# A change to a kernel

A Trainium2 kernel in raw Bass for eight cores. Each change is traced through the code before it is run; then its result is given, and at the end why.

## The inputs

From the reference program:

~~~python
kernel_name = 'mk_adj_resnorm_d1_adj_r2_348090'
_drawn_inputs = setup_inputs
def setup_inputs(seed: int=0):
    np.random.seed(seed)
    _w = jnp.asarray
    def _rec_inputs():
        import jax
        import jax.numpy as jnp
        _gk = jax.random.key(seed)
        x = -9.806e-05 + 1 * jax.random.normal(jax.random.fold_in(_gk, 1), (8192, 128), jnp.float32)
        _w = (1.0 + jnp.arange(8192, dtype=jnp.float32)) ** (-0.5)
        _w = _w / _w.mean()
        _pij = jnp.clip(0.00195312 * _w[:, None] * _w[None, :], 0.0, 1.0)
        _a = jax.random.uniform(jax.random.fold_in(_gk, 2), (8192, 8192)) < _pij
        _a = jnp.logical_or(_a, jnp.eye(8192, dtype=bool))
        _af = _a.astype(jnp.float32)
        adj = _af
        return (x, adj)
    x, adj = _rec_inputs()
    def _L0_gnn_setup():
        import jax, jax.numpy as jnp
        import numpy as np
        N, F_IN, HEADS, F_OUT = (2048, 128, 4, 32)
        DENSITY = 0.05
        key = jax.random.key(seed)
        k_x, k_adj, k_w, k_as, k_ad, k_b = jax.random.split(key, 6)
        x = jax.random.normal(k_x, (N, F_IN), dtype=jnp.float32)
        adj = (jax.random.uniform(k_adj, (N, N)) < DENSITY).astype(jnp.float32)
        adj = jnp.maximum(adj, jnp.eye(N, dtype=jnp.float32))
        weight = jax.random.normal(k_w, (HEADS * F_OUT, F_IN), dtype=jnp.float32) * 0.1
        att_src = jax.random.normal(k_as, (1, HEADS, F_OUT), dtype=jnp.float32) * 0.1
        att_dst = jax.random.normal(k_ad, (1, HEADS, F_OUT), dtype=jnp.float32) * 0.1
        bias = jax.random.normal(k_b, (HEADS * F_OUT,), dtype=jnp.float32) * 0.1
        return {'x': x, 'adj_matrix': adj, 'weight': weight, 'att_src': att_src, 'att_dst': att_dst, 'bias': bias}
    _L0_gnn_all = _L0_gnn_setup()
    _L0_gnn_in = {k: v for k, v in _L0_gnn_all.items() if k in ('weight', 'att_src', 'att_dst', 'bias')}
    del _L0_gnn_all
    return {'x': x, 'adj': adj, 'L0_gnn_weight': _L0_gnn_in['weight'], 'L0_gnn_att_src': _L0_gnn_in['att_src'], 'L0_gnn_att_dst': _L0_gnn_in['att_dst'], 'L0_gnn_bias': _L0_gnn_in['bias']}
def setup_inputs(seed=0):
    import zlib
    import numpy as np
    out = dict(_drawn_inputs(seed))
    spreads = {}
    factors = {}
    for name, (base, spread) in spreads.items():
        noise = np.random.default_rng([zlib.crc32(name.encode()), seed]).standard_normal(out[name].shape)
        drawn = base * np.exp(spread * noise) if base else spread * noise
        out[name] = jnp.asarray(drawn.astype(out[name].dtype))
    for name, factor in factors.items():
        out[name] = (out[name] * factor).astype(out[name].dtype)
    return out
~~~

## The kernel

This version passes the check below.

~~~python
from contextlib import ExitStack
import numpy as np
import concourse.bass as bass
from concourse import mybir
ALU = mybir.AluOpType
ACT = mybir.ActivationFunctionType
AX = mybir.AxisListType
F32 = mybir.dt.float32
I32 = mybir.dt.int32
F16 = mybir.dt.float16
BF16 = mybir.dt.bfloat16
F8 = mybir.dt.float8e4
P = 128
NCORES = 8
STEEP = 2.0 ** 30
FEATURE_SCALE = 2.0 ** 15
LEAK = 0.2
EPS = 1e-5
RING = 8
ROUND = 1
CHUNK = 8
PIECE = 8
VALS = 3
EARLY_STEPS = 4
HIGH_LAG = 1
LOW_LAG = 2
PART = 2
LAST_BY_TILE = 4
CUT = 2.0 ** -6
GROUPS = ((0, 1), (1, 2), (2, 4), (4, 8))
PE_ORDER = "p0 d0 z d1 s0 s1 d2 s2 d3 s3 s4 s5 s6 p1 p2 s7 p3 t b p4 p5 p6 p7".split()
ACT_ORDER = "p0 d0 d1 d2 d3 c0 p1 c1 p2 p3 c2 e0 p4 p5 e1 h0 h1 q p6 p7 c3 e2 h2 h3 e3".split()
DVE_ORDER = ("l0 l1 z l2 t0 l3 f0 f1 l4 f2 f3 l5 l6 l7 f4 f5 c0 c1 f6 t1 k0 a k1 b c2 n0 g t2 r1 n1 w0 k2 f7 m0 w1 m1 x0 m2 x1 "
             "c3 n2 r2 t3 m3 k3 r3 x2 x3 w2 w3").split()
ROW_HEADS = (3, 2, 1, 0)
EARLY_ROUNDS = 4
AHEAD = 4
LEFT_OUT = 6
EARLY_LEFT = 3
BY_POOL = (2, 3)
ACT_HEADS = (2, 3, 2, 3, 2, 3, 2, 3)
FIRST_HEADS = (2, 2, 2, 2, 2, 2, 2, 2)
def gat_resnorm(nc, xT, x_own, adj, w_nat_in, w_t_in, att_src, att_dst, bias, out):
    K, N = xT.shape
    ND = x_own.shape[0]
    HEADS, FO = att_src.shape[1], att_src.shape[2]
    HF = HEADS * FO
    EXT = HF + 2 * HEADS
    NT, DT = N // P, ND // P
    NR, NCH, NPIECE = NT // ROUND, NT // CHUNK, 2 * NT // PIECE
    V = FO + 1
    HALF = 2 * V
    SPAN = 2 * HALF
    ROW = HEADS * V
    MERGED, LAST = HEADS - 1, HEADS - 1
    SHARED = MERGED * V
    FIRST_KIND = SHARED + HALF
    SECOND_KIND = FIRST_KIND + SHARED
    SUMS = SECOND_KIND + FIRST_KIND
    BANK = 512
    PER_BANK = BANK // EXT
    NH = ND // BANK
    NPART = DT // PART
    assert K == P and HF == P and ND == CHUNK * P and HEADS == 4 and SUMS <= BANK and DT == 8 and LEFT_OUT % PART == 0
    assert NCH == 8 and HEADS * NT <= 256 and EXT <= 136
    assert RING == NCH and NT % RING == 0 and ROUND == 1 and LAST_BY_TILE <= RING
    with ExitStack() as ctx:
        def sb(name, shape, dt=F32):
            return ctx.enter_context(nc.sbuf_tensor(name, shape, dt))
        def sem(name):
            return ctx.enter_context(nc.semaphore(name))
        ps = ctx.enter_context(nc.psum_tensor("ps", [P, DT, BANK], F32))
        feat = sb("feat", [P, NT, HEADS, SPAN], F16)
        x_cols = sb("x_cols", [P, NCH, ND])
        masks = sb("masks", [P, RING, HEADS, ND], F8)
        hs = sb("hs", [P, NT, EXT])
        d_rows = sb("d_rows", [P, HEADS, ND])
        val = sb("val", [P, VALS, PIECE * HF])
        s_all = sb("s_all", [P, NT, HEADS])
        wgt = sb("wgt", [P, 2, NT, HEADS])
        wgt_n = sb("wgt_n", [P, 2, NT, HEADS])
        w_s16 = sb("w_s16", [P, HEADS], BF16)
        w_abs = sb("w_abs", [P, HF + HEADS])
        x_max = sb("x_max", [P, NCH])
        size_w = sb("size_w", [P, HEADS])
        slack_w = sb("slack_w", [P, HEADS])
        ref_s = sb("ref_s", [P, HEADS])
        d_rel = sb("d_rel", [P, DT, HEADS])
        q_own = sb("q_own", [P, DT, HEADS + 1])
        part_max = sb("part_max", [P, HEADS + 1])
        row_max = sb("row_max", [HEADS + 1, 1])
        diag_max = sb("diag_max", [HEADS + 1, HEADS + 1])
        glob = sb("glob", [P, HEADS + 1])
        head_size = sb("head_size", [P, HEADS])
        inv_size = sb("inv_size", [P, HEADS])
        ident = sb("ident", [P, P])
        ones = sb("ones", [P, P])
        head_mask = sb("head_mask", [P, HEADS])
        w_nat = sb("w_nat", [P, K])
        att = sb("att", [P, 2])
        att_cols = sb("att_cols", [P, 8])
        w_ext = sb("w_ext", [P, EXT])
        w_rep = sb("w_rep", [P, HEADS, P])
        xb = sb("xb", [P, DT, HF])
        bias_rows = sb("bias_rows", [P, HF])
        inv_den = sb("inv_den", [P, DT, HEADS])
        stats = sb("stats", [P, DT, 6])
        mean_var = sb("mean_var", [P, DT, 2])
        var_eps = sb("var_eps", [P, DT])
        rstd = sb("rstd", [P, DT])
        minus_half = sb("minus_half", [P, DT])
        minus_mean = sb("minus_mean", [P, DT])
        shift = sb("shift", [P, DT])
        a_f8 = x_cols[:, :, :].bitcast(F8).rearrange("p c (j n) -> p (c j) n", n=ND)
        a_words = a_f8.bitcast(I32)
        m_words = masks[:, :, :, :].bitcast(I32)
        x16 = x_cols[:, :, :].bitcast(BF16).rearrange("p c (n k) -> p c n k", k=2)[:, :, :, 1]
        h_of = hs[:, :, 0:HF].rearrange("p t (h f) -> p t h f", h=HEADS)
        s_of = hs[:, :, HF:HF + HEADS]
        d_of = hs[:, 0:DT, HF + HEADS:EXT]
        wgt_s = w_rep[:, :, :].rearrange("p h (a b) -> p (h a b)", a=1).rearrange("p (k t h) -> p k t h", k=2, h=HEADS)
        hs_flat = hs[:, :, :].rearrange("p t k -> p (t k)")
        both_kinds = {True: ps[:, :, 0:2 * FIRST_KIND].rearrange("p t (q c) -> p t q c", q=2),
                      False: ps[:, :, 0:2 * ROW].rearrange("p t (q c) -> p t q c", q=2)}
        y = hs_flat[:, 0:DT * HF].rearrange("p (t k) -> p t k", t=DT)
        main_rows = hs_flat[:, DT * HF:DT * (HF + FIRST_KIND)].rearrange("p (t k) -> p t k", t=DT)
        main = main_rows.rearrange("p t (h v) -> p t h v", h=HEADS + 1)
        by_level = feat[:, :, :, :].rearrange("p t h (l k v) -> p t l k h v", l=2, k=2)
        by_kind = feat[:, :, :, :].rearrange("p t h (l k v) -> p l k t h v", l=2, k=2)
        rough = ps[:, 7, 0:HEADS * NT]
        att_psum = ps[:, 7, 0:2 * HEADS]
        w_sums = ps[:, 6, 0:HF + HEADS]
        max_rows = ps[0:HEADS + 1, 6, 0:P]
        max_all = ps[:, 6, P:P + HEADS + 1]
        w_in = sem("w_in")
        w_t_there = sem("w_t_there")
        first_half_in = sem("first_half_in")
        att_in = sem("att_in")
        x_in = [sem(f"x_in{c}") for c in range(NCH)]
        own_in = sem("own_in")
        consts = sem("consts")
        w_psum = sem("w_psum")
        w_ready = sem("w_ready")
        att_ready = sem("att_ready")
        rel_ready = sem("rel_ready")
        d_rel_ready = sem("d_rel_ready")
        q_ready = sem("q_ready")
        proj_psum = sem("proj_psum")
        hs_copied = sem("hs_copied")
        d_psum = sem("d_psum")
        d_copied = sem("d_copied")
        x_maxed = sem("x_maxed")
        rough_psum = sem("rough_psum")
        s_ready = sem("s_ready")
        prep = sem("prep")
        max_psum = sem("max_psum")
        exps = sem("exps")
        wgt_ready = sem("wgt_ready")
        val_ready = sem("val_ready")
        high_done = sem("high_done")
        rest_done = sem("rest_done")
        den_done = sem("den_done")
        den_step = sem("den_step")
        den_by_pool = sem("den_by_pool")
        adj_in = [sem(f"adj_in{r}") for r in range(RING // ROUND)]
        cmp_s = sem("cmp_s")
        cmp_v = sem("cmp_v")
        wanted_done = sem("wanted_done")
        masks_ready = sem("masks_ready")
        tile_used = sem("tile_used")
        sums_done = sem("sums_done")
        epi = sem("epi")
        xb_ready = sem("xb_ready")
        mv_ready = sem("mv_ready")
        rstd_step = sem("rstd_step")
        shift_ready = sem("shift_ready")
        norm_by_scalar = sem("norm_by_scalar")
        norm_by_vector = sem("norm_by_vector")
        stored = sem("stored")
        def group_of(jt):
            return next(g for g, (first, end) in enumerate(GROUPS) if first * CHUNK <= jt < end * CHUNK)
        def act_heads(i):
            return FIRST_HEADS[i] if i < len(FIRST_HEADS) else ACT_HEADS[i % len(ACT_HEADS)]
        def by_scalar(i):
            return sum(act_heads(j) > 0 for j in range(i + 1))
        def rows_needed(h):
            return (ROW_HEADS.index(h) + 1) * NH
        def part(k):
            return slice(k * PART, (k + 1) * PART)
        def piece(n):
            return slice(n // 2 * PIECE, (n // 2 + 1) * PIECE), n % 2, val[:, n % VALS, :].rearrange(
                "p (t h f) -> p t h f", t=PIECE, h=HEADS)
        def columns(tiles, level, kind):
            first = level * HALF + kind * V
            return feat[:, tiles, :, first:first + FO]
        def pieces_at(i):
            n = i // 4 + 2
            return (n,) if i >= 8 and i % 4 == 0 and n < NPIECE else ()
        block = ctx.enter_context(nc.Block())
        @block.sync
        def _(sp):
            sp.dma_start(w_nat[:, :], w_nat_in).then_inc(w_in, 16)
            half = CHUNK * P // 2
            sp.dma_start(x_cols[:, 0, 0:half], xT[:, 0:half]).then_inc(first_half_in, 16)
            sp.dma_start(x_cols[:, 0, half:2 * half], xT[:, half:2 * half]).then_inc(x_in[0], 16)
            for c in range(1, NCH):
                sp.dma_start(x_cols[:, c, :], xT[:, c * CHUNK * P:(c + 1) * CHUNK * P]).then_inc(x_in[c], 16)
            sp.wait_ge(tile_used, NT // 2)
            sp.dma_start(xb[:, :, :], x_own.rearrange("(t p) k -> p t k", p=P)).then_inc(own_in, 16)
            sp.dma_start(bias_rows[:, :], bias.rearrange("(a n) -> a n", a=1).to_broadcast([P, HF])).then_inc(own_in, 16)
            for k in range(NPART):
                if k < NPART - 1:
                    sp.wait_ge(norm_by_scalar, k + 1)
                else:
                    sp.wait_ge(norm_by_vector, 1)
                sp.dma_start(out[k * PART * P:(k + 1) * PART * P, :].rearrange("(t p) k -> p t k", p=P),
                             y[:, part(k), :]).then_inc(stored, 16)
            sp.wait_ge(stored, 16 * NPART)
        @block.gpsimd
        def _(gp):
            gp.memset(ident[:, :], 0.0).then_inc(consts, 1)
            gp.memset(head_mask[:, :], 0.0).then_inc(consts, 1)
            gp.memset(ones[:, :], 1.0).then_inc(consts, 1)
            gp.memset(minus_half[:, :], -0.5).then_inc(consts, 1)
            gp.wait_ge(consts, 4)
            gp.affine_select(out=head_mask[:, :], in_=head_mask[:, :], compare_op=ALU.is_gt, fill=1.0,
                             base=0, pattern=[[FO, HEADS]], channel_multiplier=-1).then_inc(consts, 1)
            gp.affine_select(out=ident[:, :], in_=ident[:, :], compare_op=ALU.not_equal, fill=1.0,
                             base=0, pattern=[[-1, P]], channel_multiplier=1).then_inc(consts, 1)
            gp.wait_ge(consts, 6)
            gp.affine_select(out=head_mask[:, :], in_=head_mask[:, :], compare_op=ALU.is_gt, fill=0.0,
                             base=FO, pattern=[[FO, HEADS]], channel_multiplier=-1).then_inc(consts, 1)
            def load_edges(r):
                slot = r * ROUND % RING
                if r < RING // ROUND:
                    c = slot // (RING // 2)
                    gp.wait_ge(proj_psum, c + 1)
                    gp.wait_ge(x_maxed, c + 1)
                    gp.wait_ge(rough_psum, c + 1)
                    if r == 0:
                        gp.wait_ge(d_psum, HEADS * NH)
                    if r >= AHEAD:
                        gp.wait_ge(adj_in[r - AHEAD], 16)
                else:
                    gp.wait_ge(tile_used, (r + 1) * ROUND - RING)
                gp.dma_start(a_f8[:, slot:slot + ROUND, :],
                             adj[r * ROUND * P:(r + 1) * ROUND * P, :].rearrange("(j p) n -> p j n", p=P)
                             ).then_inc(adj_in[slot // ROUND], 16)
            for r in range(RING // ROUND):
                load_edges(r)
            def denominators(k):
                g = BY_POOL[k]
                tiles = slice(GROUPS[g][0] * CHUNK, GROUPS[g][1] * CHUNK)
                last = by_kind[:, :, :, tiles, :, FO]
                gp.wait_ge(exps, g + 1)
                for kind in range(2):
                    op = gp.tensor_scalar(wgt_s[:, kind, tiles, :], wgt[:, kind, tiles, :], FEATURE_SCALE, 1.0, ALU.mult, ALU.mult)
                op.then_inc(den_step, 1)
                gp.wait_ge(den_step, 2 * k + 1)
                for kind in range(2):
                    op = gp.tensor_copy(last[:, 0, kind, :, :], wgt_s[:, kind, tiles, :])
                op.then_inc(den_step, 1)
                gp.wait_ge(den_step, 2 * k + 2)
                for kind in range(2):
                    op = gp.tensor_tensor(last[:, 1, kind, :, :], wgt_s[:, kind, tiles, :], last[:, 0, kind, :, :], ALU.subtract)
                op.then_inc(den_by_pool, 1)
            denominators(0)
            for r in range(RING // ROUND, NR):
                if r == RING // ROUND + 4:
                    denominators(1)
                load_edges(r)
            gp.wait_ge(masks_ready, NR)
            gp.wait_ge(own_in, 32)
            gp.tensor_tensor(xb[:, :, :], xb[:, :, :],
                             bias_rows[:, :].rearrange("p (a n) -> p a n", a=1).to_broadcast([P, DT, HF]),
                             ALU.add).then_inc(xb_ready, 1)
            for k in range(NPART):
                gp.wait_ge(mv_ready, k + 1)
                gp.tensor_scalar(minus_mean[:, part(k)], mean_var[:, part(k), 0], -1.0, 1.0, ALU.mult, ALU.mult)
                gp.tensor_scalar(var_eps[:, part(k)], mean_var[:, part(k), 1], EPS, 1.0, ALU.add, ALU.mult).then_inc(rstd_step, 1)
                gp.wait_ge(rstd_step, 2 * k + 1)
                gp.tensor_tensor(rstd[:, part(k)], var_eps[:, part(k)], minus_half[:, part(k)], ALU.pow).then_inc(rstd_step, 1)
                if k < NPART - 1:
                    gp.wait_ge(rstd_step, 2 * k + 2)
                    gp.tensor_tensor(shift[:, part(k)], minus_mean[:, part(k)], rstd[:, part(k)], ALU.mult).then_inc(shift_ready, 1)
        @block.tensor
        def _(pe):
            pe.wait_ge(w_in, 16)
            pe.wait_ge(att_ready, 1)
            pe.matmul(att_psum, w_nat[:, :], att_cols[:, :], start=True, stop=True).then_inc(w_psum, 1)
            pe.wait_ge(w_t_there, 16)
            pe.wait_ge(w_ready, 1)
            def sums_of_weights(_):
                pe.wait_ge(w_ready, 4)
                pe.matmul(w_sums, ones[:, :], w_abs[:, :], start=True, stop=True).then_inc(w_psum, 1)
            def rough_terms(c):
                pe.wait_ge(x_in[c], 16)
                if c == 0:
                    pe.wait_ge(w_ready, 3)
                for t in range(CHUNK):
                    place = (c * CHUNK + t) * HEADS
                    mm = pe.matmul(rough[:, place:place + HEADS], x16[:, c, t * P:(t + 1) * P], w_s16[:, :],
                                   start=True, stop=True)
                mm.then_inc(rough_psum, 1)
            def project(c):
                if c == 0:
                    pe.wait_ge(first_half_in, 16)
                else:
                    pe.wait_ge(x_in[c], 16)
                if c == 1:
                    pe.wait_ge(d_copied, HEADS * NH)
                if c >= 2:
                    pe.wait_ge(hs_copied, c - 1)
                for t in range(CHUNK):
                    if c == 0 and t == CHUNK // 2:
                        pe.wait_ge(x_in[c], 16)
                    bank, place = 3 * (c % 2) + t // PER_BANK, t % PER_BANK * EXT
                    mm = pe.matmul(ps[:, bank, place:place + EXT], x_cols[:, c, t * P:(t + 1) * P], w_ext[:, :],
                                   start=True, stop=True)
                mm.then_inc(proj_psum, 1)
            def destination_rows(k):
                if k == 0:
                    pe.wait_ge(w_ready, 3)
                for half in range(NH):
                    n = k * NH + half
                    if n >= 3:
                        pe.wait_ge(d_copied, n - 2)
                    pe.matmul(ps[:, 3 + n % 3, :], w_rep[:, ROW_HEADS[k], :], x_cols[:, 0, half * BANK:(half + 1) * BANK],
                              start=True, stop=True).then_inc(d_psum, 1)
            def turn_largest(_):
                pe.wait_ge(prep, 2)
                pe.transpose(max_rows, part_max[:, :], ident[:, :]).then_inc(max_psum, 1)
            def spread_largest(_):
                pe.wait_ge(prep, 4)
                pe.matmul(max_all, ones[0:HEADS + 1, :], diag_max[:, :], start=True, stop=True).then_inc(max_psum, 1)
            for what in PE_ORDER:
                {"s": rough_terms, "z": sums_of_weights, "p": project, "d": destination_rows, "t": turn_largest, "b": spread_largest}[what[0]](
                    int(what[1:] or 0))
            def products(jt, t):
                slot, nodes, own = jt % RING, slice(t * P, (t + 1) * P), t < LEFT_OUT
                merged = MERGED if own else HEADS
                for h in range(merged):
                    for level in range(2):
                        pe.matmul(both_kinds[own][:, t, :, h * V:(h + 1) * V], masks[:, slot, h, nodes],
                                  feat[:, jt, h, level * HALF:(level + 1) * HALF].rearrange("p (k v) -> p k v", k=2),
                                  start=jt == 0 and h == 0 and level == 0, stop=False, skip_group_check=True)
                if own:
                    pe.matmul(ps[:, t, SHARED:FIRST_KIND], masks[:, slot, LAST, nodes], by_level[:, jt, :, 0, LAST, :],
                              start=False, stop=False, skip_group_check=True)
                    pe.matmul(ps[:, t, SECOND_KIND + SHARED:SUMS], a_f8[:, RING + slot, nodes], by_level[:, jt, :, 1, LAST, :],
                              start=False, stop=False, skip_group_check=True)
                place = SECOND_KIND if own else 2 * ROW
                for level in range(2):
                    mm = pe.matmul(ps[:, t, place:place + merged * V], a_f8[:, slot, nodes], by_level[:, jt, level, 1, 0:merged, :],
                                   start=False, stop=jt == NT - 1 and level == 1, skip_group_check=True)
                if jt == NT - 1:
                    mm.then_inc(sums_done, 1)
                elif t == DT - 1:
                    mm.then_inc(tile_used, 1)
            def tile_ready(jt):
                if jt % ROUND == 0:
                    pe.wait_ge(masks_ready, jt // ROUND + 1)
                if jt % PIECE == 0:
                    pe.wait_ge(rest_done, 2 * (jt // PIECE) + 2)
                    for g, (first, _) in enumerate(GROUPS):
                        if jt == first * CHUNK:
                            if g in BY_POOL:
                                pe.wait_ge(den_by_pool, BY_POOL.index(g) + 1)
                            else:
                                pe.wait_ge(den_done, 2 * (g + 1))
            pe.wait_ge(hs_copied, NCH)
            pe.wait_ge(prep, 5)
            for jt in range(NT - LAST_BY_TILE):
                tile_ready(jt)
                for t in range(DT):
                    products(jt, t)
            for t in range(DT):
                for jt in range(NT - LAST_BY_TILE, NT):
                    if t == 0:
                        tile_ready(jt)
                    products(jt, t)
        @block.scalar
        def _(act):
            with nc.allow_non_contiguous_dma(reason="two columns of 128 values"):
                act.dma_start(att[:, 0:1], att_src.rearrange("a h (f o) -> (a h f) o", o=1)).then_inc(att_in, 16)
                act.dma_start(att[:, 1:2], att_dst.rearrange("a h (f o) -> (a h f) o", o=1)).then_inc(att_in, 16)
            act.dma_start(w_ext[:, 0:HF], w_t_in).then_inc(w_t_there, 16)
            def compare(i):
                if i >= RING:
                    act.wait_ge(tile_used, i - RING + 1)
                act.wait_ge(s_ready, group_of(i) + 1)
                if i == 0:
                    act.wait_ge(d_copied, HEADS * NH)
                for h in range(act_heads(i)):
                    op = act.activation(masks[:, i % RING, h, :], d_rows[:, h, :], ACT.Relu,
                                        bias=s_all[:, i, h:h + 1], saturate=False)
                op.then_inc(cmp_s, 1)
            def high(n):
                tiles, kind, v = piece(n)
                act.wait_ge(val_ready, n + 1)
                act.activation(columns(tiles, 0, kind), v, ACT.Copy).then_inc(high_done, 1)
            def copy_projected(c):
                act.wait_ge(proj_psum, c + 1)
                for b, first in enumerate(range(0, CHUNK, PER_BANK)):
                    n = min(PER_BANK, CHUNK - first)
                    op = act.activation(hs[:, c * CHUNK + first:c * CHUNK + first + n, :],
                                        ps[:, 3 * (c % 2) + b, 0:n * EXT].rearrange("p (t k) -> p t k", t=n), ACT.Copy)
                op.then_inc(hs_copied, 1)
            def copy_row(k):
                for half in range(NH):
                    n = k * NH + half
                    act.wait_ge(d_psum, n + 1)
                    act.activation(d_rows[:, ROW_HEADS[k], half * BANK:(half + 1) * BANK], ps[:, 3 + n % 3, :],
                                   ACT.Copy).then_inc(d_copied, 1)
            def exponentials(g):
                tiles = slice(GROUPS[g][0] * CHUNK, GROUPS[g][1] * CHUNK)
                act.wait_ge(rel_ready, g + 1)
                act.activation(wgt[:, 0, tiles, :], s_of[:, tiles, :], ACT.Exp, scale=1.0 / STEEP)
                act.activation(wgt[:, 1, tiles, :], s_of[:, tiles, :], ACT.Exp, scale=LEAK / STEEP).then_inc(exps, 1)
            def own_exponentials(_):
                act.wait_ge(d_rel_ready, 1)
                act.activation(q_own[:, :, 0:HEADS], d_rel[:, :, :], ACT.Exp, scale=(1.0 - LEAK) / STEEP)
                act.activation(q_own[:, :, HEADS], d_rel[:, :, LAST], ACT.Exp, scale=(1.0 - LEAK) / STEEP).then_inc(q_ready, 1)
            act.preload_act_table(ACT.Exp)
            for what in ACT_ORDER:
                {"p": copy_projected, "d": copy_row,
                 "e": exponentials, "q": own_exponentials, "h": high, "c": compare}[what[0]](int(what[1:] or 0))
            for i in range(EARLY_STEPS, NT):
                compare(i)
                for n in pieces_at(i - HIGH_LAG):
                    high(n)
            for k in range(NPART - 1):
                act.wait_ge(shift_ready, k + 1)
                for t in range(part(k).start, part(k).stop):
                    op = act.activation(y[:, t, :], y[:, t, :], ACT.Identity, bias=shift[:, t:t + 1], scale=rstd[:, t:t + 1])
                op.then_inc(norm_by_scalar, 1)
        @block.vector
        def _(dve):
            dve.wait_ge(att_in, 32)
            dve.wait_ge(consts, 7)
            dve.tensor_scalar(att_cols[:, 0:HEADS], head_mask[:, :], att[:, 0:1], STEEP, ALU.mult, ALU.mult)
            dve.tensor_scalar(att_cols[:, HEADS:8], head_mask[:, :], att[:, 1:2], STEEP, ALU.mult, ALU.mult).then_inc(att_ready, 1)
            dve.wait_ge(w_psum, 1)
            dve.tensor_copy(w_ext[:, HF:EXT], att_psum).then_inc(w_ready, 1)
            dve.tensor_copy(w_s16[:, :], att_psum[:, 0:HEADS]).then_inc(w_ready, 1)
            dve.tensor_copy(w_rep[:, :, :], att_psum[:, HEADS:8].rearrange("p (h o) -> p h o", o=1)
                            .to_broadcast([P, HEADS, P])).then_inc(w_ready, 1)
            dve.wait_ge(w_t_there, 16)
            dve.wait_ge(w_ready, 1)
            dve.tensor_reduce(w_abs[:, :], w_ext[:, 0:HF + HEADS].rearrange("p (k o) -> p k o", o=1), AX.X, ALU.max,
                              apply_absolute_value=True).then_inc(w_ready, 1)
            def sizes(_):
                dve.wait_ge(w_psum, 2)
                dve.tensor_reduce(size_w[:, :], w_sums[:, 0:HF].rearrange("p (h f) -> p h f", h=HEADS), AX.X, ALU.max)
                dve.tensor_scalar(slack_w[:, :], w_sums[:, HF:HF + HEADS], CUT, None, ALU.mult).then_inc(w_ready, 1)
            rows_there = set()
            def comparison(i, h):
                if h not in rows_there:
                    dve.wait_ge(d_copied, rows_needed(h))
                    rows_there.add(h)
                return dve.tensor_scalar(masks[:, i % RING, h, :], d_rows[:, h, :],
                                         s_all[:, i, h:h + 1], 0.0, ALU.add, ALU.is_gt, saturate=False)
            early = set()
            def compare_last_head(i):
                dve.wait_ge(s_ready, group_of(i) + 1)
                comparison(i, HEADS - 1)
                early.add(i)
            def compare(i):
                if i >= RING:
                    dve.wait_ge(tile_used, i - RING + 1)
                dve.wait_ge(s_ready, group_of(i) + 1)
                for h in range(act_heads(i), HEADS - (i in early)):
                    op = comparison(i, h)
                op.then_inc(cmp_v, 1)
            def keep_edges(r):
                first = r * ROUND
                slots = slice(first % RING, first % RING + ROUND)
                dve.wait_ge(cmp_v, first + ROUND)
                dve.wait_ge(cmp_s, by_scalar(first + ROUND - 1))
                dve.wait_ge(adj_in[first % RING // ROUND], 16 * (first // RING + 1))
                edges = a_words[:, slots, :].rearrange("p j (a w) -> p j a w", a=1).to_broadcast([P, ROUND, HEADS, ND // 4])
                dve.tensor_tensor(m_words[:, slots, :, :], m_words[:, slots, :, :], edges,
                                  ALU.bitwise_and).then_inc(wanted_done, 1)
            def keep_left_out(r):
                first = r * ROUND
                slots = slice(first % RING, first % RING + ROUND)
                if r == 0:
                    dve.wait_ge(proj_psum, 4)
                    dve.wait_ge(rough_psum, 4)
                dve.wait_ge(wanted_done, r + 1)
                words = slice(0, LEFT_OUT * P // 4)
                dve.tensor_tensor(a_words[:, slice(RING + slots.start, RING + slots.stop), words], a_words[:, slots, words],
                                  m_words[:, slots, LAST, words], ALU.bitwise_xor).then_inc(masks_ready, 1)
            def multiply(n):
                tiles, kind, v = piece(n)
                if n >= VALS:
                    dve.wait_ge(rest_done, n - VALS + 1)
                dve.tensor_tensor(v, h_of[:, tiles, :, :],
                                  wgt_n[:, kind, tiles, :].rearrange("p t (h o) -> p t h o", o=1)
                                  .to_broadcast([P, PIECE, HEADS, FO]), ALU.mult).then_inc(val_ready, 1)
            def low(n):
                tiles, kind, v = piece(n)
                dve.wait_ge(high_done, n + 1)
                dve.tensor_tensor(columns(tiles, 1, kind), v, columns(tiles, 0, kind), ALU.subtract).then_inc(rest_done, 1)
            def terms(g):
                tiles = slice(GROUPS[g][0] * CHUNK, GROUPS[g][1] * CHUNK)
                dve.wait_ge(hs_copied, GROUPS[g][1])
                dve.tensor_copy(s_all[:, tiles, :], s_of[:, tiles, :]).then_inc(s_ready, 1)
            def relative(g):
                n = (GROUPS[g][1] - GROUPS[g][0]) * CHUNK
                tiles = slice(GROUPS[g][0] * CHUNK, GROUPS[g][1] * CHUNK)
                dve.wait_ge(s_ready, g + 1)
                dve.tensor_tensor(s_of[:, tiles, :], s_all[:, tiles, :],
                                  ref_s[:, :].rearrange("p (a h) -> p a h", a=1).to_broadcast([P, n, HEADS]),
                                  ALU.subtract).then_inc(rel_ready, 1)
            def weights(g):
                n = (GROUPS[g][1] - GROUPS[g][0]) * CHUNK
                tiles = slice(GROUPS[g][0] * CHUNK, GROUPS[g][1] * CHUNK)
                last = by_kind[:, :, :, tiles, :, FO]
                dve.wait_ge(exps, g + 1)
                for kind in range(2):
                    op = dve.scalar_tensor_tensor(out=wgt_n[:, kind, tiles, :], in0=wgt[:, kind, tiles, :],
                                                  scalar=FEATURE_SCALE,
                                                  in1=inv_size[:, :].rearrange("p (a h) -> p a h", a=1)
                                                  .to_broadcast([P, n, HEADS]), op0=ALU.mult, op1=ALU.mult)
                op.then_inc(wgt_ready, 1)
                if g in BY_POOL:
                    dve.wait_ge(wgt_ready, g + 1)
                    return
                for kind in range(2):
                    op = dve.tensor_scalar(last[:, 0, kind, :, :], wgt[:, kind, tiles, :], FEATURE_SCALE, None, ALU.mult)
                op.then_inc(den_done, 1)
                dve.wait_ge(den_done, 2 * g + 1)
                for kind in range(2):
                    op = dve.scalar_tensor_tensor(out=last[:, 1, kind, :, :], in0=wgt[:, kind, tiles, :],
                                                  scalar=FEATURE_SCALE, in1=last[:, 0, kind, :, :],
                                                  op0=ALU.mult, op1=ALU.subtract)
                op.then_inc(den_done, 1)
                dve.wait_ge(wgt_ready, g + 1)
            def largest(c):
                if c == 0:
                    dve.wait_ge(first_half_in, 16)
                dve.wait_ge(x_in[c], 16)
                dve.tensor_reduce(x_max[:, c:c + 1], x_cols[:, c, :], AX.X, ALU.max,
                                  apply_absolute_value=True).then_inc(x_maxed, 1)
            def maxima(_):
                dve.wait_ge(rough_psum, NCH)
                dve.tensor_reduce(part_max[:, 0:HEADS], rough.rearrange("p (t h) -> p h t", h=HEADS), AX.X,
                                  ALU.max).then_inc(prep, 1)
                dve.wait_ge(x_maxed, NCH)
                dve.tensor_reduce(part_max[:, HEADS:HEADS + 1], x_max[:, :], AX.X, ALU.max).then_inc(prep, 1)
            def maxima_of_all(_):
                dve.wait_ge(max_psum, 1)
                dve.tensor_reduce(row_max[:, :], max_rows, AX.X, ALU.max).then_inc(prep, 1)
                dve.wait_ge(prep, 3)
                dve.tensor_scalar(diag_max[:, :], ident[0:HEADS + 1, 0:HEADS + 1], row_max[:, 0:1], None,
                                  ALU.mult).then_inc(prep, 1)
            def references(_):
                dve.wait_ge(max_psum, 2)
                dve.tensor_copy(glob[:, :], max_all).then_inc(prep, 1)
                dve.wait_ge(prep, 5)
                dve.wait_ge(w_ready, 5)
                dve.scalar_tensor_tensor(out=ref_s[:, :], in0=slack_w[:, :], scalar=glob[:, HEADS:HEADS + 1],
                                         in1=glob[:, 0:HEADS], op0=ALU.mult, op1=ALU.add).then_inc(prep, 1)
                dve.tensor_scalar(head_size[:, :], size_w[:, :], glob[:, HEADS:HEADS + 1], 1e-30, ALU.mult,
                                  ALU.max).then_inc(prep, 1)
                dve.wait_ge(prep, 7)
                relative(0)
                dve.reciprocal(inv_size[:, :], head_size[:, :]).then_inc(prep, 1)
                dve.tensor_tensor(d_rel[:, :, :], d_of, ref_s[:, :].rearrange("p (a h) -> p a h", a=1)
                                  .to_broadcast([P, DT, HEADS]), ALU.add).then_inc(d_rel_ready, 1)
                dve.wait_ge(prep, 8)
            for what in DVE_ORDER:
                {"t": terms, "r": relative, "w": weights, "m": multiply, "x": low, "c": compare, "k": keep_edges, "n": keep_left_out,
                 "l": largest, "z": sizes, "f": compare_last_head, "a": maxima, "b": maxima_of_all, "g": references}[what[0]](int(what[1:] or 0))
            EPI = 8
            def attention(k):
                tiles = part(k)
                dve.wait_ge(sums_done, tiles.stop)
                if k == 0:
                    dve.wait_ge(q_ready, 1)
                own = tiles.start < LEFT_OUT
                n = HEADS + own
                first = both_kinds[own][:, tiles, 0, :].rearrange("p t (h v) -> p t h v", h=n)
                dve.tensor_tensor(main[:, tiles, 0:n, :], first,
                                  q_own[:, tiles, 0:n].rearrange("p t (h o) -> p t h o", o=1)
                                  .to_broadcast([P, PART, n, V]), ALU.mult).then_inc(epi, 1)
                place = SECOND_KIND if own else 2 * ROW
                dve.wait_ge(epi, k * EPI + 1)
                dve.tensor_tensor(main_rows[:, tiles, 0:n * V], main_rows[:, tiles, 0:n * V], ps[:, tiles, place:place + n * V],
                                  ALU.add).then_inc(epi, 1)
                place, columns = (FIRST_KIND, SHARED) if own else (ROW, ROW)
                dve.wait_ge(epi, k * EPI + 2)
                if own:
                    dve.tensor_tensor(main[:, tiles, LAST, :], main[:, tiles, LAST, :], main[:, tiles, HEADS, :], ALU.add)
                dve.tensor_tensor(main_rows[:, tiles, 0:columns], main_rows[:, tiles, 0:columns],
                                  ps[:, tiles, place:place + columns], ALU.subtract).then_inc(epi, 1)
                dve.wait_ge(epi, k * EPI + 3)
                dve.reciprocal(inv_den[:, tiles, :], main[:, tiles, 0:HEADS, FO]).then_inc(epi, 1)
                dve.wait_ge(epi, k * EPI + 4)
                dve.tensor_tensor(inv_den[:, tiles, :], inv_den[:, tiles, :],
                                  head_size[:, :].rearrange("p (a h) -> p a h", a=1).to_broadcast([P, PART, HEADS]),
                                  ALU.mult).then_inc(epi, 1)
                dve.wait_ge(epi, k * EPI + 5)
                dve.tensor_tensor(y[:, tiles, :].rearrange("p t (h f) -> p t h f", h=HEADS),
                                  main[:, tiles, 0:HEADS, 0:FO],
                                  inv_den[:, tiles, :].rearrange("p t (h o) -> p t h o", o=1)
                                  .to_broadcast([P, PART, HEADS, FO]), ALU.mult).then_inc(epi, 1)
            def residual_stats(k):
                tiles = part(k)
                if k == 0:
                    dve.wait_ge(xb_ready, 1)
                dve.wait_ge(epi, k * EPI + 6)
                dve.tensor_tensor(y[:, tiles, :], y[:, tiles, :], xb[:, tiles, :], ALU.add).then_inc(epi, 1)
                dve.wait_ge(epi, k * EPI + 7)
                for t in range(tiles.start, tiles.stop):
                    op = dve.bn_stats(stats[:, t, :], y[:, t, :])
                op.then_inc(epi, 1)
                dve.wait_ge(epi, k * EPI + 8)
                for t in range(tiles.start, tiles.stop):
                    op = dve.bn_aggr(mean_var[:, t, :], stats[:, t, :])
                op.then_inc(mv_ready, 1)
            def normalise_last():
                dve.wait_ge(rstd_step, 2 * NPART)
                for t in range(part(NPART - 1).start, part(NPART - 1).stop):
                    op = dve.tensor_scalar(y[:, t, :], y[:, t, :], mean_var[:, t, 0:1], rstd[:, t:t + 1],
                                           ALU.subtract, ALU.mult)
                op.then_inc(norm_by_vector, 1)
            for i in range(EARLY_STEPS, NT):
                compare(i)
                if i - 2 >= EARLY_LEFT:
                    keep_left_out(i - 2)
                if i > EARLY_ROUNDS:
                    keep_edges(i - 1)
                for n in pieces_at(i - LOW_LAG):
                    low(n)
                for n in pieces_at(i):
                    multiply(n)
            keep_edges(NT - 1)
            keep_left_out(NT - 2)
            keep_left_out(NT - 1)
            for k in range(NPART):
                attention(k)
                residual_stats(k)
            normalise_last()
def kernel(x, adj, L0_gnn_weight, L0_gnn_att_src, L0_gnn_att_dst, L0_gnn_bias):
    import concourse.bacc as bacc
    from concourse.bass_utils import run_bass_kernel_spmd
    x, adj, weight = np.asarray(x), np.asarray(adj), np.asarray(L0_gnn_weight)
    rows = x.shape[0] // NCORES
    shared = {"in_w_nat": weight, "in_w_t": np.ascontiguousarray(weight.T), "in_att_src": np.asarray(L0_gnn_att_src),
              "in_att_dst": np.asarray(L0_gnn_att_dst), "in_bias": np.asarray(L0_gnn_bias)}
    in_maps = []
    for core in range(NCORES):
        own = slice(core * rows, (core + 1) * rows)
        x_c = np.roll(x, -core * rows, axis=0)
        in_maps.append({"in_xT": np.ascontiguousarray(x_c.T), "in_x_own": np.ascontiguousarray(x[own]),
                        "in_adj": np.roll(np.ascontiguousarray(adj[:, own]), -core * rows, axis=0), **shared})
    nc = bacc.Bacc("TRN2", target_bir_lowering=False, num_devices=NCORES)
    names = ["xT", "x_own", "adj", "w_nat", "w_t", "att_src", "att_dst", "bias"]
    args = [nc.dram_tensor("in_" + n, in_maps[0]["in_" + n].shape, mybir.dt.from_np(in_maps[0]["in_" + n].dtype), kind="ExternalInput").ap()
            for n in names]
    out = nc.dram_tensor("out_rows", (rows, x.shape[1]), F32, kind="ExternalOutput").ap()
    gat_resnorm(nc, *args, out)
    r = run_bass_kernel_spmd(nc, in_maps, core_ids=list(range(NCORES)))
    return np.concatenate([r.results[core]["out_rows"] for core in range(NCORES)], axis=0)
~~~

## The check

Each version is built for the chip and then run in the instruction-level simulator with its race detector on. The run must end, and the outputs must be finite and agree with the reference within bounds. A version can fail by a data race, a semaphore race, a deadlock, NaN or inf, wrong values, a read of memory that it has not written, or a refusal by the build. The simulator fills memory that was never written with NaN and refuses most reads of bytes that still belong to an earlier tile.

## Change 1, to the kernel above

~~~diff
--- before.py
+++ after.py
@@ -28,10 +28,10 @@
 LAST_BY_TILE = 4
 CUT = 2.0 ** -6
 GROUPS = ((0, 1), (1, 2), (2, 4), (4, 8))
-PE_ORDER = "p0 d0 z d1 s0 s1 d2 s2 d3 s3 s4 s5 s6 p1 p2 s7 p3 t b p4 p5 p6 p7".split()
-ACT_ORDER = "p0 d0 d1 d2 d3 c0 p1 c1 p2 p3 c2 e0 p4 p5 e1 h0 h1 q p6 p7 c3 e2 h2 h3 e3".split()
-DVE_ORDER = ("l0 l1 z l2 t0 l3 f0 f1 l4 f2 f3 l5 l6 l7 f4 f5 c0 c1 f6 t1 k0 a k1 b c2 n0 g t2 r1 n1 w0 k2 f7 m0 w1 m1 x0 m2 x1 "
-             "c3 n2 r2 t3 m3 k3 r3 x2 x3 w2 w3").split()
+PE_ORDER = "p0 s0 d0 z s1 d1 s2 s3 d2 s4 d3 s5 s6 s7 p1 t b p2 p3 p4 p5 p6 p7".split()
+ACT_ORDER = "p0 d0 d1 d2 d3 c0 p1 c1 p2 e0 c2 p3 e1 p4 h0 p5 h1 p6 p7 c3 e2 h2 e3 q h3".split()
+DVE_ORDER = ("l0 l1 l2 z l3 t0 l4 f0 l5 c0 c1 l6 l7 a f2 b c2 t1 g f3 f4 r1 k0 f5 k1 w0 f6 n0 m0 m1 t2 n1 c3 x0 k2 r2 w1 x1 n2 "
+             "t3 f7 m2 k3 r3 m3 w2 w3 x2 x3").split()
 ROW_HEADS = (3, 2, 1, 0)
 EARLY_ROUNDS = 4
 AHEAD = 4
@@ -39,7 +39,7 @@
 EARLY_LEFT = 3
 BY_POOL = (2, 3)
 ACT_HEADS = (2, 3, 2, 3, 2, 3, 2, 3)
-FIRST_HEADS = (2, 2, 2, 2, 2, 2, 2, 2)
+FIRST_HEADS = (2, 3, 2, 2, 2, 2, 2, 2)
 def gat_resnorm(nc, xT, x_own, adj, w_nat_in, w_t_in, att_src, att_dst, bias, out):
     K, N = xT.shape
     ND = x_own.shape[0]
@@ -171,6 +171,8 @@
         sums_done = sem("sums_done")
         epi = sem("epi")
         xb_ready = sem("xb_ready")
+        residual_done = sem("residual_done")
+        stats_done = sem("stats_done")
         mv_ready = sem("mv_ready")
         rstd_step = sem("rstd_step")
         shift_ready = sem("shift_ready")
@@ -274,15 +276,27 @@
             gp.tensor_tensor(xb[:, :, :], xb[:, :, :],
                              bias_rows[:, :].rearrange("p (a n) -> p a n", a=1).to_broadcast([P, DT, HF]),
                              ALU.add).then_inc(xb_ready, 1)
-            for k in range(NPART):
+            def residual(k):
+                gp.wait_ge(epi, (k + 1) * 6)
+                gp.tensor_tensor(y[:, part(k), :], y[:, part(k), :], xb[:, part(k), :], ALU.add).then_inc(residual_done, 1)
+            def power(k):
                 gp.wait_ge(mv_ready, k + 1)
-                gp.tensor_scalar(minus_mean[:, part(k)], mean_var[:, part(k), 0], -1.0, 1.0, ALU.mult, ALU.mult)
                 gp.tensor_scalar(var_eps[:, part(k)], mean_var[:, part(k), 1], EPS, 1.0, ALU.add, ALU.mult).then_inc(rstd_step, 1)
+                if k < NPART - 1:
+                    gp.tensor_scalar(minus_mean[:, part(k)], mean_var[:, part(k), 0], -1.0, 1.0, ALU.mult, ALU.mult)
                 gp.wait_ge(rstd_step, 2 * k + 1)
                 gp.tensor_tensor(rstd[:, part(k)], var_eps[:, part(k)], minus_half[:, part(k)], ALU.pow).then_inc(rstd_step, 1)
                 if k < NPART - 1:
                     gp.wait_ge(rstd_step, 2 * k + 2)
                     gp.tensor_tensor(shift[:, part(k)], minus_mean[:, part(k)], rstd[:, part(k)], ALU.mult).then_inc(shift_ready, 1)
+            gp.wait_ge(xb_ready, 1)
+            residual(0)
+            residual(1)
+            power(0)
+            residual(2)
+            power(1)
+            power(2)
+            power(3)
         @block.tensor
         def _(pe):
             pe.wait_ge(w_in, 16)
@@ -573,7 +587,7 @@
             for what in DVE_ORDER:
                 {"t": terms, "r": relative, "w": weights, "m": multiply, "x": low, "c": compare, "k": keep_edges, "n": keep_left_out,
                  "l": largest, "z": sizes, "f": compare_last_head, "a": maxima, "b": maxima_of_all, "g": references}[what[0]](int(what[1:] or 0))
-            EPI = 8
+            EPI = 6
             def attention(k):
                 tiles = part(k)
                 dve.wait_ge(sums_done, tiles.stop)
@@ -606,17 +620,18 @@
                                   main[:, tiles, 0:HEADS, 0:FO],
                                   inv_den[:, tiles, :].rearrange("p t (h o) -> p t h o", o=1)
                                   .to_broadcast([P, PART, HEADS, FO]), ALU.mult).then_inc(epi, 1)
-            def residual_stats(k):
+            def residual_last():
+                tiles = part(NPART - 1)
+                dve.wait_ge(epi, NPART * EPI)
+                dve.wait_ge(xb_ready, 1)
+                dve.tensor_tensor(y[:, tiles, :], y[:, tiles, :], xb[:, tiles, :], ALU.add).then_inc(residual_done, 1)
+            def moments(k):
                 tiles = part(k)
-                if k == 0:
-                    dve.wait_ge(xb_ready, 1)
-                dve.wait_ge(epi, k * EPI + 6)
-                dve.tensor_tensor(y[:, tiles, :], y[:, tiles, :], xb[:, tiles, :], ALU.add).then_inc(epi, 1)
-                dve.wait_ge(epi, k * EPI + 7)
+                dve.wait_ge(residual_done, k + 1)
                 for t in range(tiles.start, tiles.stop):
                     op = dve.bn_stats(stats[:, t, :], y[:, t, :])
-                op.then_inc(epi, 1)
-                dve.wait_ge(epi, k * EPI + 8)
+                op.then_inc(stats_done, 1)
+                dve.wait_ge(stats_done, k + 1)
                 for t in range(tiles.start, tiles.stop):
                     op = dve.bn_aggr(mean_var[:, t, :], stats[:, t, :])
                 op.then_inc(mv_ready, 1)
@@ -640,8 +655,13 @@
             keep_left_out(NT - 2)
             keep_left_out(NT - 1)
             for k in range(NPART):
+                if k >= 2:
+                    moments(k - 2)
+                if k == NPART - 1:
+                    moments(k - 1)
                 attention(k)
-                residual_stats(k)
+            residual_last()
+            moments(NPART - 1)
             normalise_last()
 def kernel(x, adj, L0_gnn_weight, L0_gnn_att_src, L0_gnn_att_dst, L0_gnn_bias):
     import concourse.bacc as bacc
~~~

### Trace

1. Hunks in order.
 - `PE_ORDER`, `ACT_ORDER`, `DVE_ORDER`: setup steps reordered. They touch PSUM banks 0-7, `x_cols` aliased by `a_f8`, `masks`, `val`, `feat`, `prep`, `rest_done` and the other setup counters.
 - `FIRST_HEADS[1]` 2 to 3: `masks` slot 1, head 2.
 - New semaphores `residual_done`, `stats_done`.
 - GpSimd tail: residual adds on `y`, `power(k)`, `minus_mean` moved.
 - `EPI` 8 to 6.
 - `residual_stats` split into `residual_last` and `moments`.
 - Final DVE loop interleaved.

2. PE order and banks. `p0` writes banks 0-2. `s0` writes bank 7 columns 0-31 over `att_psum`; can DVE still be reading it? `rough_terms(0)` has `pe.wait_ge(w_ready, 3)`, and the third increment is on the last `att_psum` reader. `s0` also reads the first half of chunk 0, covered by `first_half_in` waited in `p0`. `d0..d3` use banks 3-5; n=3 waits `d_copied` 1, n=7 waits 5. `p1` takes banks 3-5 after `d_copied` 8. `p2` waits `hs_copied` 1 and `p3` waits 2. Every bank is released before reuse.

3. Bank 6. `z` writes `w_sums`; `t` overwrites columns 0-127 after `prep` 2. DVE's `z` precedes `a` in its strict FIFO, so both readers in `sizes` finish before `a` raises `prep` to 2. `b` waits `prep` 4, after `row_max` is read. Products wait `prep` 5, raised by the copy out of `max_all`, after `a` has read bank 7. Closed.

4. `x_cols` overwritten by adjacency. r=0 needs `proj_psum` 1, `x_maxed` 1, `rough_psum` 1 and `d_psum` 8; r=4..7 need the first three at 2. Do counts still name chunks? The orders keep p0,p1,... and s0,s1,... and l0,l1,... ascending, so 2 means chunks 0 and 1. From `n0` on, the `n` steps write slots 8 upward (chunks 2 and 3) after `proj_psum` 4 and `rough_psum` 4; `l2`, `l3` are far earlier on DVE, and `a` waits `x_maxed` 8.

5. Deadlock walk, first part. DVE `z` needs `w_psum` 2; PE reaches `z` after `d0`, which has no copy wait. `t0` needs `hs_copied` 1, from ACT `p0`. `f0` needs `d_copied` 2; `c0` (head 2) needs 4, hence `d1`, whose n=3 waits `d_copied` 1. `a` needs `rough_psum` 8: s7 is before `p1`, and the `d` steps before it need only ACT's `d` copies. PE `t` needs `a`; DVE `b` needs `t`; PE `b` needs `prep` 4. `t1` needs `hs_copied` 2: ACT `c0` waits `s_ready` 1, already given, then `p1`. `g` needs `max_psum` 2. ACT `p2` waits for PE `p2`, behind `b`, satisfied before DVE `g`. No loop.

6. Middle part. ACT `e0` needs `rel_ready` 1 from `g`. DVE `k0` needs `cmp_v` 1, `cmp_s` 1; `k1` needs both at 2, `cmp_s` from ACT `c1` before `p2`. `w0` needs `exps` 1. `n0` needs PE `p3`, which needs `hs_copied` 2. `t2` needs `hs_copied` 4: ACT `e0 c2 p3`. ACT `e1` needs `r1`, ahead of `k0`. ACT `p4` needs PE `p4` with `hs_copied` 3; `h0` needs `m0`, behind `n0`. `x0` waits `h0`; `w1` waits `exps` 2; `x1` waits `h1`, behind `p5`, whose matmuls need `hs_copied` 4. All arrive.

7. End of setup. `t3` needs `hs_copied` 8, ACT `p7` before `c3`. `m2` uses `val` slot 2 and group 1 weights from `w1`. `k3` needs `cmp_s` 4 from ACT `c3`. `m3` reuses slot 0 after `rest_done` 1, from `x0`. `w2` needs `exps` 3 from `e2`; `w3` needs 4: ACT `h2` waits `val_ready` 3 from `m2`, then `e3` waits `rel_ready` 4 from `r3`. ACT `q` waits `d_rel_ready`, given in `g`; then `h3`, so `x3` finishes. Each of m0-m3, x0-x3, k0-k3 and n0-n2 appears once, ascending. The loop resumes with `compare(4)`, then at i=5 `n3` waits `wanted_done` 4 and `keep_edges(4)` follows.

8. `FIRST_HEADS[1] = 3`. An empty DVE range would leave `op` unset if 1 were in `early`. The new list drops `f1`, so `c1` runs `range(3, 4)`: head 3. ACT writes heads 0-2, so all four are written. `c0`, `c2`, `c3` and 4-7 are early with `range(2, 3)`; f4-f7 are present. `by_scalar(1)` stays 2. ACT already produces head 2 by Relu in later steps, with `saturate=False` alike. Closed.

9. Counts of `epi`. `attention` has six increments, waits at 6k+1 to 6k+5. GpSimd's `residual(k)` waits 6(k+1): 6, 12, 18. The last, on DVE, waits 24. The sixth increment is carried by the `y` multiply itself. The old seventh and eighth are moved to the new semaphores, so the count closes.

10. `residual_done` has two incrementing engines; can DVE's add supply the count meant for `residual(2)`? At k=3 DVE runs `moments(1)`, `moments(2)`, then `attention(3)`. `moments(2)` waits 3, all from GpSimd. `residual_last` comes later and raises it to 4; `moments(3)` waits 4. The increments are ordered.

11. Cross-engine cycle at the tail. DVE: A0 A1 M0 A2 M1 M2 A3, last. GpSimd: R0 R1 P0 R2 P1 P2 P3. M0 needs R0. P0 needs M0. R2 needs A2 and P0; A2 follows M0 with no GpSimd wait. M1 needs R1; M2 needs R2, available. P1, P2 follow, P3 needs M3, which needs only DVE's own add. It terminates.

12. `power(k)`: `minus_mean` now issues after the increment on `var_eps`. Could `shift` read it early? `shift` waits `rstd_step` 2k+2, carried by `pow`, issued later than `minus_mean`. The Trainium skill's GPSIMD reference says each core takes instructions in order and completion needs all eight cores, so `pow` done covers it. For k=3 `minus_mean` and `shift` are unused: `normalise_last` uses `mean_var` and waits 8.

13. `y` hazards. R(k) writes SBUF floats k*256 to k*256+255 of `y`, disjoint from `main` at 1024 upward and from other parts. `bn_stats` waits `residual_done`; `bn_aggr` waits `stats_done` k+1. ACT overwrites `y` after `shift_ready`, which follows `mv_ready`, hence `bn_stats`. GpSimd adds touch SBUF only, fp32, legal. `xb` is complete by `xb_ready` 1 on both consumers. Store DMAs retain the norm semaphores.

14. Forecast: no fault follows from the traced lines. The riskiest new access is GpSimd's in-place add on `y` shared with DVE statistics and DVE's own last add; `dve.wait_ge(residual_done, k + 1)`, with `moments(2)` before `residual_last`, closes it. A pass is expected.

Verdict before the run: it passes the check (chance of passing: 90 in 100).

### Result

The version passed the check. It also gave the right result on a Trainium2 chip.

## Why change 1 passed

A near version failed with a data race:

~~~text
RaceCondition: Single-core race (core 0)
WRITE(masks) without proper synchronization with prior op WRITE(masks) which is DVE instruction #18, but this WRITE is only synchronized with DVE instructions through #13.
Prior Instruction I-6095 : DVE TensorScalarPtr wait:S[s_ready]>=1 out=[dt.float8e4@masks_set+7168:[[32768, 128], [1, 1024]]] in=[dt.float32@d_rows_set+3072:[[4096, 128], [1, 1024]], dt.float32@s_all_set+7:[[256, 128], [1, 1]], 0] op0=AluOpType.add reverse0=False op1=AluOpType.is_gt reverse1=False apply_transpose=False is_tensor_scalar_addr=False is_scalar_tensor_tensor=False is_tensor_tensor_scan=False negate_second_output=False  update:S[cmp_v]++1
[cut]
~~~

From that version to this one:

~~~diff
--- before.py
+++ after.py
@@ -31,5 +31,5 @@
 PE_ORDER = "p0 s0 d0 z s1 d1 s2 s3 d2 s4 d3 s5 s6 s7 p1 t b p2 p3 p4 p5 p6 p7".split()
 ACT_ORDER = "p0 d0 d1 d2 d3 c0 p1 c1 p2 e0 c2 p3 e1 p4 h0 p5 h1 p6 p7 c3 e2 h2 e3 q h3".split()
-DVE_ORDER = ("l0 l1 l2 z l3 t0 l4 f0 l5 c0 c1 l6 l7 f1 a f2 b c2 t1 g f3 f4 r1 k0 f5 k1 w0 f6 n0 m0 m1 t2 n1 c3 x0 k2 r2 w1 x1 n2 "
+DVE_ORDER = ("l0 l1 l2 z l3 t0 l4 f0 l5 c0 c1 l6 l7 a f2 b c2 t1 g f3 f4 r1 k0 f5 k1 w0 f6 n0 m0 m1 t2 n1 c3 x0 k2 r2 w1 x1 n2 "
              "t3 f7 m2 k3 r3 m3 w2 w3 x2 x3").split()
 ROW_HEADS = (3, 2, 1, 0)
~~~

The easiest place to break was head 3 of slot 1 in `masks`. In `DVE_ORDER`, `c1` now stands before any `f1`. `compare` runs `for h in range(act_heads(i), HEADS - (i in early))`; with `FIRST_HEADS[1]` at 3 and 1 absent from `early`, that is `range(3, 4)`, so DVE writes head 3 exactly once. `f1` is left out of the list, and that keeps it right.

The near version kept `f1` between `l7` and `a`, after `c1`. `compare_last_head` has no guard against a comparison already made: it calls `comparison(i, HEADS - 1)` again, with no wait on `cmp_v` and no increment. The message fits: its prior instruction writes `masks_set+7168` (slot 1 at 4096, head 3 at 3072) with `s_all_set+7` (tile 1, head 3) and carries `update:S[cmp_v]++1`, which is `c1`. The second WRITE is likely `f1`. The only differing token is `f1`.

The rule comes from the message: two DVE writes to the same bytes need a wait that covers the first, or an explicit drain, between them, and queue order alone does not count. The kernel before the change ran `f1` before `c1`, so `early` held 1 and `c1` did head 2 only.

The trace in hindsight. The forecast was right. Step 8 decided it: it ran `range(3, 4)` for `c1`, found `f1` dropped and all four heads written, though it did not name the double write that a kept `f1` would cause. Step 12 rests on Pool order: "each core takes instructions in order and completion needs all eight cores, so `pow` done covers it". The Trainium skill's GPSIMD page says completion does not hold back the next Pool instruction. What does hold is that each core finishes its share of `minus_mean` before its share of `pow`, so all eight shares of `pow` done implies `minus_mean` done. The words quoted say this, so the step stands. The result settles the doubts on waits and counts in steps 5 to 7 and 9 to 11.

To carry over. When an order list is reshuffled and an early step shares a write with a later one through a set such as `early`, check that the early step still comes first or is gone, and that each head of each slot is written exactly once.
